# A change to a kernel

A Trainium2 kernel in Tile. Each change is traced through the code before it is run; then its result is given, and at the end why.

## The inputs

From the reference program:

~~~python
kernel_name = 'mk_cond_resid_d1_seqx_r2_324d77'
_drawn_inputs = setup_inputs
def setup_inputs(seed: int=0):
    np.random.seed(seed)
    _w = jnp.asarray
    def _rec_inputs():
        import jax
        import jax.numpy as jnp
        _rk = jax.random.key(seed)
        x = 7.22e-05 + 1 * jax.random.normal(jax.random.fold_in(_rk, 1), (16, 512, 1024), jnp.float32)
        _lenS = 512 - jax.random.randint(jax.random.fold_in(_rk, 7), (16,), 0, max(1, 512 // 4) + 1, jnp.int32)
        _lenS2 = 512 - jax.random.randint(jax.random.fold_in(_rk, 8), (16,), 0, max(1, 512 // 4) + 1, jnp.int32)
        cond_2048 = jax.random.bernoulli(jax.random.fold_in(_rk, 11), 0.5063, (16, 1024)).astype(jnp.float32)
        return (x, cond_2048)
    x, cond_2048 = _rec_inputs()
    def _L0_cond_setup():
        import jax, jax.numpy as jnp
        import numpy as np
        NH = 8
        NEG = -1e+30
        key = jax.random.key(seed)
        k1, k2, k3, k4 = jax.random.split(key, 4)
        B, D, T = (4, 512, 1024)
        x = jax.random.normal(k1, (B, D, T), dtype=jnp.float32)
        mask = jax.random.randint(k2, (B, T), 0, 2).astype(jnp.float32)
        lim = float(np.sqrt(6.0 / (D + D)))
        Wq = jax.random.uniform(k3, (D, D), dtype=jnp.float32, minval=-lim, maxval=lim)
        Wo = jax.random.uniform(k4, (D, D), dtype=jnp.float32, minval=-lim, maxval=lim)
        return {'x': x, 'mask': mask, 'Wq': Wq, 'Wo': Wo}
    _L0_cond_all = _L0_cond_setup()
    _L0_cond_in = {k: v for k, v in _L0_cond_all.items() if k in ('Wq', 'Wo')}
    del _L0_cond_all
    return {'x': x, 'cond_2048': cond_2048, 'L0_cond_Wq': _L0_cond_in['Wq'], 'L0_cond_Wo': _L0_cond_in['Wo']}
def setup_inputs(seed=0):
    import zlib
    import numpy as np
    out = dict(_drawn_inputs(seed))
    spreads = {}
    factors = {}
    for name, (base, spread) in spreads.items():
        noise = np.random.default_rng([zlib.crc32(name.encode()), seed]).standard_normal(out[name].shape)
        drawn = base * np.exp(spread * noise) if base else spread * noise
        out[name] = jnp.asarray(drawn.astype(out[name].dtype))
    for name, factor in factors.items():
        out[name] = (out[name] * factor).astype(out[name].dtype)
    return out
~~~

## The kernel

This version passes the check below. Parts that the changes do not touch are left out, as marked.

~~~python
from contextlib import ExitStack, contextmanager
import numpy as np
import concourse.bacc as bacc
import concourse.bass as bass
import concourse.tile as tile
from concourse import mybir
from concourse.bass_utils import run_bass_kernel_spmd
from concourse.masks import make_identity
F32 = mybir.dt.float32
F32R = mybir.dt.float32r
F16 = mybir.dt.float16
I32 = mybir.dt.int32
AF = mybir.ActivationFunctionType
ALU = mybir.AluOpType
AX = mybir.AxisListType
PS = bass.MemoryType.PSUM
P = 128
D = 512
T = 1024
H = 8
DK = 64
NP = H // 2
DC = D // P
TB = T // P
SCALE = 0.125
NEG = -1.0e30
C = 544
CT = C - 512
CX = 560
HG = H // 2
NB = TB + 1
NMIN = 384
MMAX = 18.0
LIFT = 15 * float(np.log(2.0))
MMIN = 2.0 ** -13
SX = 256.0
SW = 4096.0
XMAX = 32768.0
WMAX = 16384.0
HPO = 300
RATES = {"T": 1.0, "D": 0.55, "A": 0.3, "X": 0.3}
MOST = {"T": 2.0, "D": 1.3, "A": 1.1, "X": 1.0}
APART = 2.4
class Fast:
    def __init__(self, ctx, tc, x, x_nat, mask_t, wq_t, wo_t, out):
# ... lines 46 to 50 left out
        pool = lambda name, bufs, **k: ctx.enter_context(tc.tile_pool(name=name, bufs=bufs, **k))
        self.const = pool("const", 1)
        self.one = pool("one", 1)
# ... lines 54 to 56 left out
        self.S = self.ps_s.tile([P, 5 * 512], F32, tag="s", name="pss")
        self.st = {}
# ... lines 59 to 68 left out
    def sb(self, shape, dt, tag, bufs=1):
        return self.one.tile(shape, dt, tag=tag, bufs=bufs, name=tag)
    def pm(self, shape):
        return self.ps_m.tile(shape, F32, tag="m", name="pm")
    def then(self, i):
        if self.last_pe is not None:
            self.tc.add_manual_dep(i.ins, self.last_pe.name,
                                   mybir.DependencyInfo(mybir.DependencyClass.NoSync, mybir.DependencyReason.DATA),
                                   reason="products keep the order of the text")
        self.last_pe = self.pe = i.ins
        return i
    def mm(self, out, lhsT, rhs, start=True, stop=True):
        return self.then(self.nc.tensor.matmul(out, lhsT=lhsT, rhs=rhs, start=start, stop=stop))
    def tr(self, out, x, ident):
        return self.then(self.nc.tensor.transpose(out, x, ident))
    def setup(self, mask_t):
        nc, const = self.nc, self.const
        B = self.B
        fixed = self.fixed = lambda name, shape, dt=F32: const.tile(shape, dt, name=name)
# ... lines 88 to 95 left out
        def iota(name, shape, pattern, base=0, mult=0, dt=F32):
            t = fixed(name, shape, dt)
            nc.gpsimd.iota(t, pattern=pattern, base=base, channel_multiplier=mult,
                           allow_small_or_imprecise_dtypes=True)
            return t
# ... lines 101 to 107 left out
        self.row = iota("row", [P, C - NMIN], [[1, C - NMIN]], NMIN, 0)
        self.n = fixed("n", [P, B])
        self.lo = fixed("lo", [P, B, TB], F16)
        self.oht = fixed("oht", [P, B, TB, NB], F16)
        self.hit = fixed("hit", [P, B, 5])
# ... lines 113 to 123 left out
    def setup2(self):
# ... lines 125 to 136 left out
        self.big = fixed("big", [P, self.B + 2 * DC])
        self.half = fixed("half", [P, 2])
        nc.vector.tensor_tensor(self.half, self.quad[:, 0::2], self.quad[:, 1::2], ALU.add)
        self.sel, self.hm, self.tokt = {}, {}, {}
        a = self.sel[32] = fixed("sel32", [P, 2, H])
# ... lines 142 to 156 left out
        nc.vector.scalar_tensor_tensor(self.tokt[16], self.hm[16][:, 1:2], -16.0, self.tokt[32], ALU.mult, ALU.add)
    def load(self, name, c, half=None, after=None):
        if name not in self.w:
            self.w[name] = tuple(self.fixed("w" + name + k, [P, DC, D], F16) for k in "hl")
        cols = slice(0, D) if half is None else slice(half * D // 2, (half + 1) * D // 2)
        raw = self.sb([P, D], F32, "xa", 16)[:, cols]
        self.once(self.nc.sync.dma_start(out=raw, in_=self.src[name][c * P:(c + 1) * P, cols]), after)
        self.raw[name, c, half] = raw, cols
    def split(self, name, c, half=None):
        self.drip(("s", name), 0.65, lambda: self.split_now(name, c, half), "A")
    def split_now(self, name, c, half):
        nc = self.nc
        raw, cols = self.raw[name, c, half]
        hi, lo = (w[:, c, cols] for w in self.w[name])
        with self.behind(*self.exp):
            nc.scalar.activation(hi, raw, AF.Copy, scale=SW)
        nc.vector.scalar_tensor_tensor(lo, raw, SW, hi, ALU.mult, ALU.subtract)
    def order(self):
        nc, B = self.nc, self.B - 2
# ... lines 176 to 178 left out
        for j in range(TB):
            self.mm(pn, lhsT=self.on16, rhs=mh[:, :, j], start=(j == 0), stop=(j == TB - 1))
        key = self.sb([P, B], F32, "sc", 3)
        nc.vector.scalar_tensor_tensor(key, pn, 32.0, self.number, ALU.mult, ALU.add)
        more = self.sb([P, B, B], F16, "c", 5)
# ... lines 184 to 186 left out
        nc.vector.tensor_scalar(rank, rank, 2.0, None, ALU.add)
        at = self.at16
        nc.vector.tensor_tensor(at, rank.unsqueeze(1).broadcast_to([P, B, B]), self.number.unsqueeze(2).broadcast_to([P, B, B]),
                                ALU.is_equal)
        who = self.sb([P, B, B], F16, "c", 5)
        nc.vector.tensor_tensor(who, at, self.number.unsqueeze(1).broadcast_to([P, B, B]), ALU.mult)
        nc.vector.tensor_reduce(self.base, who, AX.X, ALU.add)
        nc.vector.tensor_copy(self.first_row, self.base[0:1, :])
        nc.vector.tensor_scalar(self.base, self.base, float(T), None, ALU.mult)
    def sort(self, b0, b1):
        nc, B = self.nc, self.B - 2
        n, bs = b1 - b0, slice(b0 - 2, b1 - 2)
        mh = self.sb([P, 4, TB], F16, "mhs")[:, :n]
        each = self.sb([P, n, TB, B], F16, "tmp", 2)
        nc.vector.tensor_tensor(each, self.at16[:, bs].unsqueeze(2).broadcast_to([P, n, TB, B]),
                                self.later16.rearrange("p b j -> p j b").unsqueeze(1).broadcast_to([P, n, TB, B]), ALU.mult)
        with nc.allow_low_precision(reason="one of the terms is 0 or 1, the others are 0"):
            nc.vector.tensor_reduce(mh, each, AX.X, ALU.add)
        return mh
    def active(self, b0, b1):
        nc = self.nc
        if b0:
            mh = self.sort(b0, b1)
            self.act = mh, mh
            return
        B = b1 - b0
        mb = self.sb([P, B, TB], F32, "sc", 3)
        nc.vector.tensor_scalar(mb, self.mt[:, b0:b1], 0.5, None, ALU.is_gt)
        mh = self.sb([P, B, TB], F16, "mh")
        nc.vector.tensor_copy(mh, mb)
        self.act = mb, mh
    def slots(self, b0, b1):
        nc = self.nc
        B = b1 - b0
        NC = B * TB
# ... lines 222 to 224 left out
        pr = self.pm([P, B, TB])
        self.mm(pr, lhsT=self.tri, rhs=mh, start=True, stop=False)
        for s in range(1, TB):
            self.mm(pr[:, :, s:], lhsT=self.on16, rhs=mh[:, :, :TB - s], start=False, stop=(s == TB - 1))
        pn = self.pm([P, B])
        for j in range(TB):
            self.mm(pn, lhsT=self.on16, rhs=mh[:, :, j], start=(j == 0), stop=(j == TB - 1))
        nc.vector.tensor_copy(n, pn)
        nc.vector.tensor_tensor(self.hit[:, bs], self.slot5.unsqueeze(1).broadcast_to([P, B, 5]),
# ... lines 234 to 247 left out
        nc.vector.tensor_tensor(ge, slot.unsqueeze(2).broadcast_to([P, NC, NB - 1]),
                                self.kk.unsqueeze(1).broadcast_to([P, NC, NB - 1]), ALU.is_ge)
        hi = self.sb([P, NC], F32, "tmp", 2)
        nc.vector.tensor_reduce(hi, ge, AX.X, ALU.add)
        nc.vector.scalar_tensor_tensor(self.lo[:, bs].rearrange("p b j -> p (b j)"), hi, -float(P), slot, ALU.mult, ALU.add)
        oh = self.sb([P, NC, NB], F16, "c", 5)
        nc.vector.tensor_tensor(oh, hi.unsqueeze(2).broadcast_to([P, NC, NB]),
                                self.ionb.unsqueeze(1).broadcast_to([P, NC, NB]), ALU.is_equal)
        for b in range(B):
            nc.vector.tensor_tensor(self.oht[:, b0 + b], oh[:, b * TB:(b + 1) * TB, :],
                                    self.tok.unsqueeze(2).broadcast_to([P, TB, NB]), ALU.mult)
    def facts(self, b0, b1):
        self.facts_sums(b0, b1)
        self.facts_end(b0, b1)
    def facts_sums(self, b0, b1):
        nc = self.nc
        B = b1 - b0
# ... lines 265 to 279 left out
    def facts_end(self, b0, b1):
        nc = self.nc
        B = b1 - b0
        ok = self.ok[:, b0:b1]
        t = self.sb([P, B], F32, "sc", 3)
        pe = self.pm([P, B])
        self.mm(pe, lhsT=self.on16, rhs=self.whole_masks, start=True, stop=True)
        with self.hurry():
            nc.vector.tensor_scalar(t, pe, float(T), None, ALU.is_equal)
        nc.vector.tensor_tensor(ok, ok, t, ALU.mult)
    def hot(self, b):
        nc = self.nc
        self.drip(("h", b), 1.2, lambda: self.hot_now(b))
    def hot_now(self, b):
        nc = self.nc
        ol = self.st[b]["ol"] = self.sb([P, TB, P], F16, "tmp", 2)
        lo = self.lo[:, b]
        nc.vector.tensor_tensor(ol, self.io128.unsqueeze(1).broadcast_to([P, TB, P]),
                                lo.unsqueeze(2).broadcast_to([P, TB, P]), ALU.is_equal)
    def index(self, b):
        nc = self.nc
# ... lines 301 to 304 left out
        for j in range(TB):
            self.mm(pi, lhsT=ol[:, j, :], rhs=self.oht[:, b, j, :], start=(j == 0), stop=(j == TB - 1))
        s["idx"] = self.sb([P, NB], I32, "idx", 7)
        base = float(b * T) if b < 2 else self.base[:, b - 2:b - 1]
        i = s["at"] = nc.vector.tensor_scalar(s["idx"], pi, base, None, ALU.add).ins
        with self.behind(i):
            group = self.group[b]
            if b == group[-1] and self.kept[b] > 512:
                s["tails"] = self.sb([P, 1], I32, "tails", 3)
                for k, o in enumerate(group):
                    nc.vector.tensor_copy(s["tails"][k * CT:(k + 1) * CT], self.st[o]["idx"][:CT, 4:5])
            A = s["A"] = self.wide[b]
            s["nt"] = A - 512
# ... lines 318 to 322 left out
    def behind(self, *ins):
        with ExitStack() as st:
            for i in ins:
                st.enter_context(self.tc.issue_after(i))
            yield
    def once(self, dma, after):
        if after is not None:
            self.tc.add_manual_dep(dma.ins, after.name,
                                   mybir.DependencyInfo(mybir.DependencyClass.Sync, mybir.DependencyReason.DATA),
                                   reason="other transfers come first")
    def warm(self, n):
        t = self.pm([P, P])
        for _ in range(n):
            self.mm(t, lhsT=self.on16, rhs=self.on16)
    def post(self, transfer, before=None, urgent=True):
        if self.paced:
            (self.urgent if urgent else self.spare).append([before, transfer])
        else:
            if before:
                before()
            transfer()
    def drip(self, key, cost, f, line="D", wait=0.0):
        if self.paced:
            self.lines[line].append((key, cost, f, self.now + wait))
        else:
            f()
    def pop(self, name, k=0):
        x = self.lines[name].pop(k)
        self.credit[name] -= x[1]
        x[2]()
    def need(self, key):
        for name, line in self.lines.items():
            while True:
                k = next((k for k, x in enumerate(line) if x[0] == key), None)
                if k is None:
                    break
                self.pop(name, k)
    def after(self, t):
        self.idle += t
        self.now += t
        for _ in range(self.pair):
            self.issue()
        for name, line in self.lines.items():
            self.credit[name] = min(self.credit[name] + self.rates[name] * t, MOST[name])
            while True:
                k = next((k for k, x in enumerate(line) if x[3] <= self.now), None)
                if k is None or line[k][1] > self.credit[name]:
                    break
                self.pop(name, k)
    def issue(self):
        line = self.urgent or self.spare
        if self.paced and self.pair == 1 and self.idle < (APART if len(self.urgent) + len(self.spare) < self.many else APART / 2):
            return
        if line:
            self.idle = 0.0
            before, transfer = line.pop(0)
            if before:
                before()
            transfer()
        if self.spare and self.spare[0][0]:
            self.spare[0][0]()
            self.spare[0][0] = None
    def rows(self, idx, tile):
        n = idx.shape[0]
        with self.behind(*self.pool):
            dma = self.nc.gpsimd.indirect_dma_start(out=tile[:n], out_offset=None, in_=self.x,
                                                    in_offset=bass.IndirectOffsetOnAxis(ap=idx, axis=0))
        self.once(dma, self.beat)
        self.pool = [dma.ins]
        return tile
    def gather(self, b, j):
        self.post(lambda: self.gather_now(b, j))
    def gather_now(self, b, j):
        s = self.st[b]
        if j < 4:
            s["xa"].append(self.rows(s["idx"][:, j:j + 1], self.sb([P, D], F32, "xa", 16)))
        else:
            s["xt"] = self.rows(s["idx"][:s["A"] - 512, 4:5], self.sb([P, D], F32, "xt"))
    def start(self, b):
        s = self.st[b] = {"xa": [], "hl": [], "v": [], "c": [], "xm": [], "ps": {}, "edge": {}, "parts": []}
        s["ms2"] = self.sb([P, 2 * DC], F32, "ms2", 2)
    def load_half(self, b, k, after=None):
        c, h = k // 2, k % 2
        t = self.sb([P, T // 2], F32, *((("xm", 2), ("ub", 3), ("xi", 4), ("xi", 4))[k // 2 if b < 2 else 0]))
        self.once(self.nc.sync.dma_start(out=t, in_=self.x_nat[b, c * P:(c + 1) * P, h * T // 2:(h + 1) * T // 2]), after)
        self.st[b]["xm"].append(t)
    def sum_half(self, b, k):
        self.drip(("m", b), 1.0, lambda: self.sum_now(b, k), "A")
    def sum_now(self, b, k):
        s = self.st[b]
        with self.behind(*self.exp):
            self.nc.scalar.activation(s["xm"][k], s["xm"][k], AF.Copy, accum_out=s["ms2"][:, k:k + 1])
    def load_all(self, b, c, after=None):
        if c == 0:
            self.st[b]["row"] = self.nc.values_load(self.first_row[0:1, b - 2:b - 1], engines=[mybir.EngineType.SP], min_val=0,
                                                    max_val=self.B - 1, skip_runtime_bounds_check_because="a rank's batch is one of all")
        t = self.sb([P, T], F32, "xm", 2)
        src = self.x_nat[bass.ds(self.st[b]["row"], 1), c * P:(c + 1) * P, :].rearrange("o p t -> (o p) t")
        self.once(self.nc.sync.dma_start(out=t, in_=src), after)
        self.st[b]["xm"].append(t)
    def hurry(self):
        return self.tc.high_priority(offset=HPO)
    def xsplit(self, b, dst, src, scaled=False):
        nc = self.nc
        xh, xl = self.X[b % 2][:, :DC], self.X[b % 2][:, DC:]
        with self.hurry():
            if scaled:
                nc.vector.tensor_copy(xh[dst], src)
                nc.vector.tensor_tensor(xl[dst], src, xh[dst], ALU.subtract)
            else:
                self.last_xa = nc.scalar.activation(xh[dst], src, AF.Copy, scale=SX).ins
                self.last_xs = nc.vector.scalar_tensor_tensor(xl[dst], src, SX, xh[dst], ALU.mult, ALU.subtract).ins
    def range_x(self, b, c):
        self.drip(("r", b), 0.65, lambda: self.range_now(b, c))
    def range_now(self, b, c):
        nc, s = self.nc, self.st[b]
        if c == 0:
            s["top4"] = self.sb([P, DC], F32, "top4", 2)
        self.once(nc.vector.tensor_reduce(s["top4"][:, c:c + 1], self.X[b % 2][:, c, :s["A"] + 1], AX.X, ALU.max, apply_absolute_value=True),
                  self.beat)
        if c == DC - 1:
            nc.vector.tensor_reduce(self.big[:, b:b + 1], s["top4"], AX.X, ALU.max)
    def range_w(self, name, c):
        self.drip(("w", name), 0.65, lambda: self.range_w_now(name, c))
    def range_w_now(self, name, c):
        k = self.B + DC * "qo".index(name) + c
        self.once(self.nc.vector.tensor_reduce(self.big[:, k:k + 1], self.w[name][0][:, c, :], AX.X, ALU.max, apply_absolute_value=True),
                  self.beat)
    def ranges(self):
        nc, B = self.nc, self.B
        ok = self.sb([P, B + 2 * DC], F16, "okr")
        nc.vector.tensor_scalar(ok[:, :B], self.big[:, :B], XMAX, None, ALU.is_le)
        nc.vector.tensor_scalar(ok[:, B:], self.big[:, B:], WMAX, None, ALU.is_le)
        pe = self.pm([P, B + 2 * DC])
        self.mm(pe, lhsT=self.on16, rhs=ok)
        least = self.sb([P, 1], F32, "okl")
        nc.vector.tensor_reduce(least, pe, AX.X, ALU.min)
        nc.vector.tensor_scalar(least, least, float(P), None, ALU.is_equal)
        nc.vector.tensor_scalar(self.ok, self.ok, least, None, ALU.mult)
    def xt(self, b, k):
        nc, s = self.nc, self.st[b]
        A = s["A"]
# ... lines 465 to 467 left out
        if k == 3:
            self.drip(("x", b), 0.1, lambda: self.mean_x(b), "X", 5.0)
        if n:
            x = s["xa"][k] if k < 4 else s["xt"]
            if b == 0:
                if k > 2:
# ... lines 474 to 482 left out
            else:
                self.drip(("x", b), 0.9, lambda: self.turn_x(b, k, n, x), "X")
    def turn_x(self, b, k, n, x):
        nc, s = self.nc, self.st[b]
        hs = s["hs"][:n, k:k + 1]
        t = self.sb([P, 2, D], F16, "v16" if b == 1 and k in (2, 3) else "xs", 2)
        with self.behind(*self.exp):
            nc.scalar.activation(t[:n, 0], x[:n], AF.Copy, scale=hs)
        nc.vector.scalar_tensor_tensor(t[:n, 1], x[:n], hs, t[:n, 0], ALU.mult, ALU.subtract)
        nc.sync.dma_start(out=self.X[b % 2][:, :, k * P:k * P + n], in_=t[:n].rearrange("p k d -> p (k d)"), transpose=True)
    def mean_x(self, b):
        self.need(("m", b))
        nc, s = self.nc, self.st[b]
        A = s["A"]
# ... lines 497 to 500 left out
        if b < 2:
            with self.behind(s["at"]):
                nc.vector.tensor_tensor(ms, m[:, :, 0], m[:, :, 1], ALU.add)
        nc.vector.tensor_scalar(ms, ms if b < 2 else s["ms2"][:, :DC], SX / T, None, ALU.mult)
        self.xsplit(b, (slice(None), slice(None), A), ms, True)
    def query(self, b, e, g):
        nc, s = self.nc, self.st[b]
        A = s["A"]
        if e == 0 and g == 0:
            self.need(("x", b))
        if g == 0:
            s["hl"].append(self.sb([P, 2, CX], F16, "hl", 6))
            if e == 0:
                s["mq"] = self.sb([P, DC], F32, "mq", 3)
        hl = s["hl"][e]
        cols = slice(0, A // 2) if g == 0 else slice(A // 2, A + 2)
        pq = self.pm([P, A // 2 + 2])[:, :cols.stop - cols.start]
# ... lines 518 to 520 left out
        for c in range(DC):
            for w, xx in ((wh, xh), (wh, xl), (wl, xh)):
                self.beat = self.mm(pq, lhsT=w[:, c, e * P:(e + 1) * P], rhs=xx[:, c, cols], start=(k == 0), stop=(k == 3 * DC - 1)).ins
                k += 1
        with self.hurry():
            nc.scalar.activation(hl[:, 0, cols], pq, AF.Copy, scale=1.0 / (SX * SW))
            nc.vector.scalar_tensor_tensor(hl[:, 1, cols], pq, 1.0 / (SX * SW), hl[:, 0, cols], ALU.mult, ALU.subtract)
        self.after(1.36)
        if g:
            nc.vector.tensor_tensor(s["mq"][:, e:e + 1], hl[:, 0, A:A + 1], hl[:, 1, A:A + 1], ALU.add)
            if e == DC - 1:
                nc.vector.tensor_scalar(s["mq"], s["mq"], SX, None, ALU.mult)
    def value(self, b, e):
        nc, s = self.nc, self.st[b]
        hl = s["hl"][e]
        if e == 0:
            s["sd"] = self.sb([P, DC, H], F32, "sd", 2)
        v = self.sb([P, 4, P], F32, "v", 7)
        if b == 0:
            pv = self.pm([P, 4, P])
            for k in range(4):
                for t in range(2):
                    self.mm(pv[:, k, :], lhsT=hl[:, t, k * P:(k + 1) * P], rhs=self.id16, start=(t == 0), stop=(t == 1))
            nc.scalar.copy(v, pv)
        else:
            t = self.sb([P, 2, 4, P], F16, "v16", 2)
            for k in range(2):
                nc.sync.dma_start(out=t[:, k], in_=hl[:, k, :512], transpose=True)
            s["parts"].append(t)
            s["v"].append(v)
            self.value_sum(b, e)
            return
        s["v"].append(v)
        self.squares(b, e)
    def value_sum(self, b, e):
        s = self.st[b]
        def add():
            self.once(self.nc.vector.tensor_tensor(s["v"][e], s["parts"][e][:, 0], s["parts"][e][:, 1], ALU.add), self.beat)
        def square_after():
            self.need(("va", b, e))
            with self.behind(*self.exp):
                self.squares(b, e)
        self.drip(("va", b, e), 0.65, add, "D", 5.5)
        self.drip(("v", b, e), 0.65, square_after, "A", 7.0)
    def squares(self, b, e):
        nc, s = self.nc, self.st[b]
        v = s["v"][e]
        sq = self.sb([P, 4 * P], F32, "tmp", 2)
        nc.scalar.activation(sq, v.rearrange("p k d -> p (k d)"), AF.Square)
        nc.vector.tensor_reduce(s["sd"][:, e, :], sq.rearrange("p (k d) -> p k d", d=DK), AX.X, ALU.add)
    def tails(self, b, es):
        nc, s = self.nc, self.st[b]
        A, n = s["A"], s["nt"]
        if not n:
            return
        if "tk" not in s:
            s["tk"] = self.sb([P, NP * 4 * CT], F16, "tk", 2)[:, :NP * 4 * n].rearrange("p (e t n) -> p e t n", e=NP, t=2)
            s["vt"] = self.sb([P, NP, P], F16, "vt", 2)
            s["sdt"] = self.sb([P, NP, 2], F32, "sdt", 2)
            s["hitt"] = self.sb([P, 1], F32, "hitt", 3)
            nc.vector.tensor_tensor(s["hitt"], self.tokt[n], self.n[:, b:b + 1], ALU.is_lt)
        for e in es:
            self.drip(("t", b), 0.6, lambda e=e: self.tail(b, e))
    def tail(self, b, e):
        nc, s = self.nc, self.st[b]
        A, n = s["A"], s["nt"]
        edge = s["edge"][e] = self.sb([P, 4, 2 * (C - 512)], F16, "edge", 5)[:, :, :2 * n].rearrange("p (h t) n -> p h t n", h=2)
        for h, at in enumerate((A - 2 * n, 0)):
            nc.vector.tensor_scalar(edge[:, h], s["hl"][e][:, :, at:at + 2 * n], self.half[:, h:h + 1], None, ALU.mult)
        nc.vector.tensor_tensor(s["tk"][:, e].rearrange("p t (h n) -> p t h n", h=2),
                                s["hl"][e][:, :, 512:512 + n].unsqueeze(2).broadcast_to([P, 2, 2, n]),
                                self.half.unsqueeze(1).unsqueeze(3).broadcast_to([P, 2, 2, n]), ALU.mult)
    def tail_value(self, b, es):
        nc, s = self.nc, self.st[b]
        n = s["nt"]
        if not n:
            return
        self.need(("t", b))
        pv = self.pm([P, len(es), P])
        for k, e in enumerate(es):
            for u in range(CT // n):
                self.mm(pv[u * 4 * n:(u + 1) * 4 * n, k, :], lhsT=s["tk"][:, e].rearrange("p t n -> p (t n)"), rhs=self.id16)
        g = slice(es[0], es[-1] + 1)
        nc.scalar.copy(s["vt"][:, g], pv)
        sq = self.sb([P, NP, P], F32, "tmp", 2)[:, :len(es)]
        nc.vector.tensor_tensor(sq, s["vt"][:, g], s["vt"][:, g], ALU.mult)
        t = self.sb([P, NP], F32, "sdu", 2)[:, :len(es)]
        nc.vector.tensor_reduce(t, sq, AX.X, ALU.add)
        nc.vector.tensor_tensor(s["sdt"][:, g], t.unsqueeze(2).broadcast_to([P, len(es), 2]),
                                self.hm[n].unsqueeze(1).broadcast_to([P, len(es), 2]), ALU.mult)
    def peaks(self, b, es):
        nc, s = self.nc, self.st[b]
        for e in es:
            self.need(("v", b, e))
        g = slice(es[0], es[-1] + 1)
        sm = self.smcol[:, 2 * es[0]:2 * es[-1] + 2].rearrange("p (e h) -> p e h", h=2)
        nc.vector.tensor_reduce(sm, s["sd"][:, g, :].rearrange("p e (k h) -> p e h k", h=2), AX.X, ALU.max)
        if s["nt"]:
            nc.vector.tensor_tensor(sm, sm, s["sdt"][:, g], ALU.max)
    def top(self, b, es):
        nc, s = self.nc, self.st[b]
        pt = self.pm([P, P])
        self.tr(pt, self.smcol, self.ident)
        m = s["m"] = self.sb([P, 1], F32, "m", 2)
        with self.hurry():
            nc.vector.tensor_reduce(m, pt, AX.X, ALU.max)
    def bottom(self, b, es):
        nc, s = self.nc, self.st[b]
        hs = slice(2 * es[0], 2 * es[-1] + 2)
        w = hs.stop - hs.start
        pb = self.pm([P, H])
        self.mm(pb, lhsT=s["m"].broadcast_to([P, P]), rhs=self.ident[:, :H])
        if "nm" not in s:
            s["nm"] = self.sb([P, H + 2], F32, "nm", 3)
            s["corr"] = self.sb([P, H + 2], F32, "corr", 3)
        nm = s["nm"]
        with self.hurry():
            s["top"] = nc.vector.tensor_scalar(nm[:, hs], pb[:, hs], -SCALE, LIFT, ALU.mult, ALU.add).ins
        last, nt = hs.stop == H, s["nt"]
        if last and nt:
            j = 2 if nt == CT else 1
            t = self.sb([P, 2, H], F32, "nq", 2)[:, :j]
            with self.hurry():
                nc.vector.tensor_tensor(t, self.sel[nt], nm[:, :H].unsqueeze(1).broadcast_to([P, j, H]), ALU.mult)
                nc.vector.tensor_reduce(nm[:, H:H + j], t, AX.X, ALU.add)
        okm = self.sb([P, H], F32, "okm")[:, :w]
        nc.vector.tensor_scalar(okm, nm[:, hs], LIFT - MMAX, None, ALU.is_ge)
        nc.vector.scalar_tensor_tensor(okm, nm[:, hs], LIFT - MMIN, okm, ALU.is_le, ALU.mult)
        ok1 = self.sb([P, 1], F32, "ok1")
        nc.vector.tensor_reduce(ok1, okm, AX.X, ALU.min)
        nc.vector.tensor_tensor(self.ok[:, b:b + 1], self.ok[:, b:b + 1], ok1, ALU.mult)
        if last:
            corr = s["corr"][:, :H + (0 if not nt else j)]
            self.drip(("c", b), 0.3, lambda: self.padding(b, corr, nm[:, :H + (0 if not nt else j)]), "A", 4.0)
    def padding(self, b, corr, nm):
        with self.behind(*self.exp):
            self.nc.scalar.activation(corr, nm, AF.Exp)
        self.nc.vector.tensor_scalar(corr, corr, self.npad[:, b:b + 1], None, ALU.mult)
    def pieces(self, off, A):
        cut = -(-off // 512) * 512
        if cut == off:
            cut += 512
        return [(0, min(A, cut - off))] + ([(cut - off, A)] if cut - off < A else [])
    def sums(self, b):
        s = self.st[b]
        if "z" not in s:
            s["z"] = self.sb([P, H, 4], F32, "z", 2)
            s["zt"] = self.sb([P, 2], F32, "zt", 2)
    def scores(self, b, p, half, between=None):
        nc, s = self.nc, self.st[b]
        A = s["A"]
        self.sums(b)
        hl = s["hl"][p]
        n = 2 * s["nt"]
        start = {(0, 0): 0, (1, 0): A, (0, 1): 2560 - 2 * A, (1, 1): 2560 - A} if n else {(k, h): (2 * h + k) * A for k in range(2) for h in range(2)}
        rows = slice(0, DK), slice(DK, P)
        terms = (0, 0), (0, 1), (1, 0)
        block = lambda k: slice((2 * half + k) * P, (2 * half + k + 1) * P)
        for h in range(2 if n else 0):
            o = 1024 if h == 0 else 1536 - n
            for m, (t, u) in enumerate(terms):
                self.mm(self.S[:, o:o + n], lhsT=hl[:, t, block(1 - h)], rhs=s["edge"][p][:, h, u, :], start=(m == 0), stop=(m == 2))
        first = [(0, 0, 512), (1, 0, 512 - n // 2)] + ([(0, 512, A)] if n else [])
        for k, x, y in first:
            for m, (t, u) in enumerate(terms):
                for h, (j, lo, hi) in enumerate(((k, x, y), (1 - k, A - y, A - x))):
                    o = start[j, h]
                    self.beat = self.mm(self.S[:, o + lo:o + hi], lhsT=hl[rows[h], t, block(j)], rhs=hl[rows[h], u, lo:hi],
                                        start=(m == 0), stop=(m == 2)).ins
        if between:
            between()
        self.exp = []
        for k in range(2):
            for h in range(2):
                i = 2 * half + k
                t = self.sb([P, C], F32, "p", 12)[:, :A]
                o = start[k, h]
                self.exp = [nc.scalar.activation(t, self.S[:, o:o + A], AF.Exp, bias=s["nm"][:, 2 * p + h:2 * p + h + 1], scale=SCALE,
                                                 accum_out=s["z"][:, 2 * p + h, i:i + 1]).ins]
                s["ps"][p, i, h] = t
        self.after(1.7 if b else 4.0)
    def tail_scores(self, b):
        nc, s = self.nc, self.st[b]
        A, n = s["A"], s["nt"]
        if not n:
            return
        self.sums(b)
        w = 2 * n
        per = P // w
        for j in range(NP // per):
            o = 1024 * j + 512 - A // 2
            for x, y in self.pieces(o, A):
                for m, (t, u) in enumerate(((0, 0), (0, 1), (1, 0))):
                    for r in range(per):
                        e = j * per + r
                        self.beat = self.mm(self.S[r * w:(r + 1) * w, o + x:o + y], lhsT=s["tk"][:, e, t, :], rhs=s["hl"][e][:, u, x:y],
                                            start=(m == 0), stop=(m == 2)).ins
        for j in range(NP // per):
            o = 1024 * j + 512 - A // 2
            t = self.sb([P, C], F32, "p", 12)[:, :A]
            nc.scalar.activation(t, self.S[:, o:o + A], AF.Exp, bias=s["nm"][:, H + j:H + j + 1], scale=SCALE,
                                 accum_out=s["zt"][:, j:j + 1])
            self.drip(("th", b), 1.0, lambda j=j, t=t: self.tail_halves(b, j, t), "T", 1.0 + 0.9 * j)
    def tail_halves(self, b, j, t):
        nc, s = self.nc, self.st[b]
        A, n = s["A"], s["nt"]
        w = 2 * n
        per = P // w
        th = self.sb([P, 2, C], F16, "th", 2)[:, :, :A]
        nc.vector.tensor_copy(th[:, 0], t)
        nc.vector.tensor_tensor(th[:, 1], t, th[:, 0], ALU.subtract)
        runs = NP // per
        if j == 0:
            s["td"] = self.dram.tile([runs, P, 2, A], F16, tag="td%d" % A, name="td")
        nc.sync.dma_start(out=s["td"][j], in_=th)
    def tail_spread(self, b):
        nc, s = self.nc, self.st[b]
        A, n = s["A"], s["nt"]
# ... lines 739 to 742 left out
        s["pt"] = self.sb([P, NP, C], F16, "pt")
        if n == CT:
            s["pu"] = self.sb([P, NP, C], F16, "pu")[:DK]
            low = s["pu"][:, :, :A]
# ... lines 747 to 752 left out
    def attend(self, b, p):
        nc, s = self.nc, self.st[b]
        A, nt = s["A"], s["nt"]
        CH = A // 2
# ... lines 757 to 761 left out
        def leave(g):
            with self.hurry():
                nc.scalar.copy(c[:, g * CH:(g + 1) * CH], po[g])
        for g in range(2):
            cols = slice(g * CH, (g + 1) * CH)
            po.append(self.pm([P, CH]))
            for i in range(4):
                for k in range(2):
                    self.mm(po[g][k * DK:(k + 1) * DK], lhsT=s["v"][p][:, i, k * DK:(k + 1) * DK], rhs=s["ps"][p, i, k][:, cols],
                            start=(i == 0), stop=(i == 3 and not nt))
            if not nt:
                leave(g)
            self.after(2.0)
        n = min(6 * nt, P)
        parts = [("pt", n)] + [("pu", DK)] * (nt == CT) if nt else []
        for k, (name, rows) in enumerate(parts):
            end = k == len(parts) - 1
            for g in range(2):
                self.mm(po[g], lhsT=s["vt"][:rows, p], rhs=s[name][:rows, p, g * CH:(g + 1) * CH], start=False, stop=end)
                if end:
                    leave(g)
        s["c"].append(c)
    def recip_sums(self, b, es):
        nc, s = self.nc, self.st[b]
        self.need(("c", b))
        nt, corr = s["nt"], s["corr"]
        lo, hi = 2 * es[0], 2 * es[-1] + 2
        r = self.rcol[:, 4 * lo:4 * hi]
        m = r.rearrange("p (h k) -> p h k", k=4)
        with self.hurry():
            nc.vector.tensor_tensor(m, s["z"][:, lo:hi, :], corr[:, lo:hi].unsqueeze(2).broadcast_to([P, hi - lo, 4]), ALU.subtract)
            j = 0
            if nt and hi == H:
                j = 2 if nt == CT else 1
                nc.vector.tensor_tensor(self.rcol[:, 32:32 + j], s["zt"][:, :j], corr[:, H:H + j], ALU.subtract)
            q = self.rcol[:, 4 * lo:4 * hi + j]
            nc.vector.tensor_scalar(q, q, 1e-35, 1.0 / SX, ALU.max, ALU.mult)
            nc.vector.reciprocal(q, q)
            nc.vector.tensor_tensor(m, m, self.hit[:, b, :4].unsqueeze(1).broadcast_to([P, hi - lo, 4]), ALU.mult)
            if j:
                t = self.rcol[:, 32:32 + j]
                nc.vector.tensor_tensor(t, t, s["hitt"].broadcast_to([P, j]), ALU.mult)
    def recip_rows(self, b, es):
        nc, s = self.nc, self.st[b]
        A, nt = s["A"], s["nt"]
# ... lines 807 to 811 left out
        rd = self.dram.tile([34, P], F32, tag="rd", name="rd")
# ... lines 813 to 825 left out
    def recip_last(self, b, p):
        s = self.st[b]
        self.recip_sums(b, [p])
        r = self.pm([P, 512])
        for i in range(4):
            for k in range(2):
                c = 4 * (2 * p + k) + i
                self.mm(r[k * DK:(k + 1) * DK, i * P:(i + 1) * P], lhsT=self.rcol[:, c:c + 1].broadcast_to([P, DK]), rhs=self.ident)
        s.setdefault("rp", {})[p] = r
        paced, self.paced = self.paced, False
        self.norm(b, p)
        self.paced = paced
    def norm(self, b, p):
        nc, s = self.nc, self.st[b]
        group = self.group[b]
        k = b - group[0]
        o = k * CT
        if p == 0:
            over = b == self.B - 1
            s["ch"] = self.sb([P, NP, 512], F16, "pt" if over else "ch")
            s["cl"] = self.sb([P, NP, 512], F16, "pu" if over else "cl")
            if self.kept[b] > 512:
# ... lines 848 to 851 left out
                th, tl = s["ct"]
                k += len(group) * CT
                nc.vector.tensor_copy(th[:, :, k], s["mq"])
                nc.vector.tensor_tensor(tl[:, :, k], s["mq"], th[:, :, k], ALU.subtract)
        self.drip(("n", b, p), 0.9, lambda: self.norm_scale(b, p))
        self.drip(("n", b, p), 1.1, lambda: self.norm_split(b, p, o))
    def norm_scale(self, b, p):
        nc, s = self.nc, self.st[b]
        A = s["A"]
        c = s["c"][p]
        if A < self.kept[b]:
            nc.vector.tensor_copy(c[:, A:], s["mq"][:, p:p + 1].broadcast_to([P, C - A]))
        self.once(nc.vector.tensor_tensor(c[:, :A], c[:, :A], s["rp"][p] if "rp" in s else s["rb"][:, p, :A], ALU.mult), self.beat)
        nc.vector.scalar_tensor_tensor(c[:, NMIN:A], s["nh"], s["mq"][:, p:p + 1], c[:, NMIN:A], ALU.mult, ALU.add)
    def norm_split(self, b, p, o):
        nc, s = self.nc, self.st[b]
        c = s["c"][p]
        ch, cl = s["ch"][:, p, :], s["cl"][:, p, :]
        self.once(nc.vector.tensor_copy(ch, c[:, :512]), self.beat)
        nc.vector.tensor_tensor(cl, c[:, :512], ch, ALU.subtract)
        if self.kept[b] > 512:
            th, tl = (t[:, p, o:o + CT] for t in s["ct"])
            nc.vector.tensor_copy(th, c[:, 512:])
            nc.vector.tensor_tensor(tl, c[:, 512:], th, ALU.subtract)
    def product(self, ch, cl, cols, po=None, es=range(DC)):
        if po is None:
            po = self.pm([P, D])
        self.need(("s", "o"))
        wh, wl = self.w["o"]
        for e in es:
            for k, (a, w) in enumerate(((ch, wh), (ch, wl), (cl, wh))):
                self.beat = self.mm(po[:cols.stop - cols.start], lhsT=a[:, e, cols], rhs=w[:, e, :],
                                    start=(e == 0 and k == 0), stop=(e == DC - 1 and k == 2)).ins
        return po
    def plus(self, x, po):
        self.nc.vector.scalar_tensor_tensor(x, po, 1.0 / (SX * SW), x, ALU.mult, ALU.add)
    def project(self, b, i, *part):
        s = self.st[b]
        for p in range(NP):
            self.need(("n", b, p))
        po = self.product(s["ch"], s["cl"], slice(i * P, (i + 1) * P), *part)
        x = s["xa"][i]
        with self.hurry():
            self.plus(x, po)
        self.after(2.6)
        self.scatter(s["idx"][:, i:i + 1], x)
    def late(self, b, j, tag="xi", bufs=4):
        s = self.st[b]
        self.post(lambda: self.late_now(s, b, j, *(("xg", 1) if j == 4 else (tag, bufs))), urgent=j == 4)
    def late_now(self, s, b, j, tag, bufs):
        idx = s["tails"][:len(self.group[b]) * CT] if j == 4 else s["idx"][:P if j < 8 else T - self.kept[b] - 3 * P, j:j + 1]
        s.setdefault("xi", {})[j] = self.rows(idx, self.sb([P, D], F32, tag, bufs)), idx
    def project_tail(self, b, *part):
# ... lines 905 to 907 left out
        group = self.group[b]
        n = len(group) * CT
        m = n + len(group)
        po = self.product(*s["ct"], slice(0, m), *part)
# ... lines 912 to 918 left out
    def project_means(self, b):
# ... lines 920 to 922 left out
        m = self.sb([P, 2, NP, n], F16, "um")
        for k, o in enumerate(group):
            mq = self.st[o]["mq"]
            nc.vector.tensor_copy(m[:, 0, :, k], mq)
# ... lines 927 to 931 left out
    def spread(self, group, rows):
        nc = self.nc
        ud = self.dram.tile([len(group), D], F32, tag="ud", name="ud")
        for k, row in enumerate(rows):
            nc.sync.dma_start(out=ud[k:k + 1, :], in_=row)
        for k, o in enumerate(group):
            ub = self.st[o]["ub"] = self.sb([P, D], F32, "ub", 3)
            nc.sync.dma_start(out=ub, in_=ud[k:k + 1, :].broadcast_to([P, D]))
    def rest(self, b, j):
        s = self.st[b]
        def add():
            x, idx = s["xi"][j]
            n = idx.shape[0]
            self.once(self.nc.vector.tensor_tensor(x[:n], x[:n], s["ub"][:n], ALU.add), self.beat)
        def leave():
            x, idx = s["xi"][j]
            self.scatter_now(idx, x[:idx.shape[0]])
        self.post(leave, add, False)
    def scatter(self, idx, x):
        self.post(lambda: self.scatter_now(idx, x))
    def scatter_now(self, idx, x):
        with self.behind(*(() if self.pool and self.pool[0] in self.scatters else self.pool)):
            dma = self.nc.gpsimd.indirect_dma_start(out=self.out, out_offset=bass.IndirectOffsetOnAxis(ap=idx, axis=0),
                                                    in_=x, in_offset=None)
        self.once(dma, self.beat)
        i = dma.ins
        self.tc.declare_no_dep(i, group="scatter", reason="the slots of all batches are different rows")
        self.tc.add_to_no_dep_group("scatter", i)
        self.scatters.append(i)
        self.pool = [i]
# ... lines 962 to 974 left out
    def run(self, flag):
        B = self.B
        ALL, LOW, HIGH = [0, 1, 2, 3], [0, 1], [2, 3]
        self.group = {}
        ends = list(range(B - 3, -1, -3))[::-1] + [B - 1]
        tails, rests = {}, {}
        for i, e in enumerate(ends):
            g = list(range(ends[i - 1] + 1 if i else 0, e + 1))
            for k, b in enumerate(g):
                self.group[b] = g
                rests.setdefault(min(e + 1 + (k if e < B - 3 else k // 2), B - 1), []).append(b)
# ... lines 986 to 1000 left out
        for k in range(2 * DC):
            self.sum_half(0, k)
        with self.behind(self.st[0]["at"]):
            for c in range(DC):
                self.split("q", c, 0)
# ... lines 1006 to 1032 left out
        self.value(0, 1)
        sums = lambda k: [self.sum_half(1, j) for j in (k, k + 1)]
        sums(0)
        self.tails(0, LOW)
# ... lines 1037 to 1055 left out
        L = lambda f, *a: lambda: f(*a)
        Q = lambda n, e, g: L(self.query, n, e, g)
        for b in range(B + 1):
# ... lines 1059 to 1087 left out
            if b:
                fill[0] += [L(self.drip, ("pt", b), 0.1, L(self.tail_spread, b), "T", 2.0)]
            for p in range(3):
                fill[2 * p + 2].insert(0, L(self.attend, b, p))
            after = [[], []]
            free = [("xm", 2)] * 2 + [("xs", 2)] * 2
            if n < B:
                if b in tails:
                    fill[0] += [L(self.late, o, 4)]
                    fill[5] += [L(self.project_tail, o)]
                for k, x in enumerate(rests.get(b, [])):
                    places = [("xi", 4)] * 4, free
                    fill[6 * k] += [L(self.late, x, j, *places[k][j - 5]) for j in range(5, 9)]
                    after[k] += [L(self.rest, x, j) for j in range(5, 9)]
                V = lambda e: L(self.value, n, e)
# ... lines 1103 to 1150 left out
            elif b:
                P_ = [L(self.project, o, i) for i in range(4)]
# ... lines 1153 to 1178 left out
        bad = self.const.tile([1, 1], F32, name="bad")
        self.nc.vector.tensor_reduce(bad, self.ok[0:1, :], AX.X, ALU.add)
        self.nc.vector.tensor_scalar(flag, bad, -1.0, float(B), ALU.mult, ALU.add)
def general_batch(tc, pools, consts, b, x, mask, out):
# ... lines 1183 to 1186 left out
    xt = big.tile([P, TB, D], F32, name="g_xt")
    nc.sync.dma_start(out=xt, in_=x[bs].rearrange("o (j p) d -> p (o j) d", p=P))
    cm = big.tile([P, T], F32, name="g_cm")
    nc.scalar.dma_start(out=cm, in_=mask[bs].broadcast_to([P, T]))
    rm = small.tile([P, TB], F32, name="g_rm")
    with nc.allow_non_contiguous_dma(reason="mask by token"):
        nc.scalar.dma_start(out=rm, in_=mask[bs].rearrange("o (j p) -> p (o j)", p=P))
    neg = big.tile([P, T], F32, name="g_neg")
    nc.vector.tensor_scalar(neg, cm, -1.0, -NEG, ALU.add, ALU.mult)
    xT = big.tile([P, DC, T], F32, name="g_xT")
    for c in range(DC):
        for g in range(2):
            pt = ps_t.tile([P, 4, P], F32, name="g_pt")
# ... lines 1200 to 1202 left out
    qT = big.tile([P, DC, T], F32, name="g_qT")
    for e in range(DC):
        for g in range(2):
            pq = ps_o.tile([P, 512], F32, name="g_po")
# ... lines 1207 to 1210 left out
    v = big.tile([P, TB, D], F32, name="g_v")
    for j in range(TB):
        pt = ps_t.tile([P, 4, P], F32, name="g_pt")
# ... lines 1214 to 1216 left out
    for i in range(TB):
        ctx = wrk.tile([P, D], F32, name="g_ctx")
        for h in range(H):
            r0, e = (h % 2) * DK, h // 2
            ps = ps_s.tile([P, T], F32, name="g_ps")
# ... lines 1222 to 1224 left out
            lg = wrk.tile([P, T], F32, name="g_lg")
# ... lines 1226 to 1228 left out
            mx = small.tile([P, 1], F32, name="g_mx")
            nc.vector.tensor_reduce(mx, lg, AX.X, ALU.max)
            nmx = small.tile([P, 1], F32, name="g_nmx")
            nc.vector.tensor_scalar(nmx, mx, -1.0, None, ALU.mult)
            z = small.tile([P, 1], F32, name="g_z")
            p = wrk.tile([P, T], F32, name="g_p")
            nc.scalar.activation(p, lg, AF.Exp, bias=nmx, scale=1.0, accum_out=z)
            rz = small.tile([P, 1], F32, name="g_rz")
            nc.vector.reciprocal(rz, z)
            pT = wrk.tile([P, TB, P], F32, name="g_pT")
            for g in range(2):
                pt = ps_t.tile([P, 4, P], F32, name="g_pt")
# ... lines 1241 to 1243 left out
            pc = ps_o.tile([P, DK], F32, name="g_pc")
# ... lines 1245 to 1248 left out
        cT = wrk.tile([P, 4, P], F32, name="g_cT")
        pt = ps_t.tile([P, 4, P], F32, name="g_pt")
# ... lines 1251 to 1253 left out
        po = ps_o.tile([P, 512], F32, name="g_po")
        for e in range(DC):
            nc.tensor.matmul(po, lhsT=cT[:, e, :], rhs=wo[:, e, :], start=(e == 0), stop=(e == DC - 1))
        ot = wrk.tile([P, D], F32, name="g_ot")
        nc.vector.tensor_tensor(ot, po, xt[:, i, :], ALU.add)
        nc.sync.dma_start(out=out[bs, i * P:(i + 1) * P, :].rearrange("o p d -> (o p) d"), in_=ot)
def general(tc, x, mask, wq_t, wo_t, out, B):
# ... lines 1261 to 1263 left out
    with ExitStack() as c:
        pool = lambda name, bufs, **k: c.enter_context(tc.tile_pool(name=name, bufs=bufs, **k))
# ... lines 1266 to 1268 left out
        ident = k.tile([P, P], F32, name="g_ident")
        make_identity(nc, ident)
        wq = k.tile([P, DC, D], F32, name="g_wq")
        nc.sync.dma_start(out=wq, in_=wq_t.rearrange("(c p) e -> p c e", p=P))
        wo = k.tile([P, DC, D], F32, name="g_wo")
# ... lines 1274 to 1276 left out
def attention_kernel(tc, x, x_nat, mask_t, mask, wq_t, wo_t, out):
    nc = tc.nc
    B = x.shape[0] // T
    with tc.tile_pool(name="flag", bufs=1) as fp:
        flag = fp.tile([1, 1], I32, name="flag")
# ... lines 1282 to 1285 left out
        with tc.If(bad > 0):
            first = nc.vector.memset(flag, 0)
            for i in fast.scatters:
                tc.add_manual_dep(first.ins, i.name, mybir.DependencyInfo(mybir.DependencyClass.Sync, mybir.DependencyReason.DATA),
                                  reason="the rows are written again")
            general(tc, x, mask, wq_t, wo_t, out, B)
def arrays_of(x, cond_2048, L0_cond_Wq, L0_cond_Wo):
    B = x.shape[0]
    return {
        "x_in": np.ascontiguousarray(np.transpose(x, (0, 2, 1))).reshape(B * T, D),
        "x_nat_in": np.ascontiguousarray(x),
        "mask_t_in": np.ascontiguousarray(np.transpose(cond_2048.reshape(B, TB, P), (2, 0, 1))),
        "mask_in": np.ascontiguousarray(cond_2048),
        "wq_in": np.ascontiguousarray(np.transpose(L0_cond_Wq)),
        "wo_in": np.ascontiguousarray(np.transpose(L0_cond_Wo)),
    }
def kernel(x, cond_2048, L0_cond_Wq, L0_cond_Wo):
    nc = bacc.Bacc("TRN2", target_bir_lowering=False, num_devices=1, dynamic_dma_scratch_size=4096)
    arrays = arrays_of(x, cond_2048, L0_cond_Wq, L0_cond_Wo)
    aps = [nc.dram_tensor(n, a.shape, mybir.dt.from_np(a.dtype), kind="ExternalInput").ap() for n, a in arrays.items()]
    out = nc.dram_tensor("y_out", arrays["x_in"].shape, F32, kind="ExternalOutput").ap()
    with tile.TileContext(nc) as tc:
        attention_kernel(tc, *aps, out)
    r = run_bass_kernel_spmd(nc, [arrays], core_ids=[0])
    B, d, t = x.shape
    return np.ascontiguousarray(np.transpose(r.results[0]["y_out"].reshape(B, t, d), (0, 2, 1)))
~~~

## The check

Each version is built for the chip and then run in the instruction-level simulator with its race detector on. The run must end, and the outputs must be finite and agree with the reference within bounds. A version can fail by a data race, a semaphore race, a deadlock, NaN or inf, wrong values, a read of memory that it has not written, or a refusal by the build. The simulator fills memory that was never written with NaN and refuses most reads of bytes that still belong to an earlier tile. Tile gives a tile its slot at its first write; tiles of one tag take their slots in the order in which the code first writes them, while other ready work may be reordered; a deadlock over slots is found when the kernel is built.

## Change 1, to the kernel above

~~~diff
--- before.py
+++ after.py
@@ -399,7 +399,7 @@
         else:
             s["xt"] = self.rows(s["idx"][:s["A"] - 512, 4:5], self.sb([P, D], F32, "xt"))
     def start(self, b):
-        s = self.st[b] = {"xa": [], "hl": [], "v": [], "c": [], "xm": [], "ps": {}, "edge": {}, "parts": []}
+        s = self.st[b] = {"xa": [], "hl": [], "v": [], "c": [], "xm": [], "ps": {}, "parts": []}
         s["ms2"] = self.sb([P, 2 * DC], F32, "ms2", 2)
     def load_half(self, b, k, after=None):
         c, h = k // 2, k % 2
@@ -580,13 +580,10 @@
             s["hitt"] = self.sb([P, 1], F32, "hitt", 3)
             nc.vector.tensor_tensor(s["hitt"], self.tokt[n], self.n[:, b:b + 1], ALU.is_lt)
         for e in es:
-            self.drip(("t", b), 0.6, lambda e=e: self.tail(b, e))
+            self.drip(("t", b), 0.35, lambda e=e: self.tail(b, e))
     def tail(self, b, e):
         nc, s = self.nc, self.st[b]
         A, n = s["A"], s["nt"]
-        edge = s["edge"][e] = self.sb([P, 4, 2 * (C - 512)], F16, "edge", 5)[:, :, :2 * n].rearrange("p (h t) n -> p h t n", h=2)
-        for h, at in enumerate((A - 2 * n, 0)):
-            nc.vector.tensor_scalar(edge[:, h], s["hl"][e][:, :, at:at + 2 * n], self.half[:, h:h + 1], None, ALU.mult)
         nc.vector.tensor_tensor(s["tk"][:, e].rearrange("p t (h n) -> p t h n", h=2),
                                 s["hl"][e][:, :, 512:512 + n].unsqueeze(2).broadcast_to([P, 2, 2, n]),
                                 self.half.unsqueeze(1).unsqueeze(3).broadcast_to([P, 2, 2, n]), ALU.mult)
@@ -676,14 +673,11 @@
         rows = slice(0, DK), slice(DK, P)
         terms = (0, 0), (0, 1), (1, 0)
         block = lambda k: slice((2 * half + k) * P, (2 * half + k + 1) * P)
-        for h in range(2 if n else 0):
-            o = 1024 if h == 0 else 1536 - n
+        full = ((0, 0, 512), (1, A - 512, A)), ((1, 0, 512 - n // 2), (0, n, A))
+        rim = ((1, 512 - n // 2, A), (1, 0, n // 2)), ((0, 512, A), (0, 0, n))
+        for two in [full[0], rim[0], full[1], rim[1]] if n else full:
             for m, (t, u) in enumerate(terms):
-                self.mm(self.S[:, o:o + n], lhsT=hl[:, t, block(1 - h)], rhs=s["edge"][p][:, h, u, :], start=(m == 0), stop=(m == 2))
-        first = [(0, 0, 512), (1, 0, 512 - n // 2)] + ([(0, 512, A)] if n else [])
-        for k, x, y in first:
-            for m, (t, u) in enumerate(terms):
-                for h, (j, lo, hi) in enumerate(((k, x, y), (1 - k, A - y, A - x))):
+                for h, (j, lo, hi) in enumerate(two):
                     o = start[j, h]
                     self.beat = self.mm(self.S[:, o + lo:o + hi], lhsT=hl[rows[h], t, block(j)], rhs=hl[rows[h], u, lo:hi],
                                         start=(m == 0), stop=(m == 2)).ins
~~~

### Trace

1. The diff, hunk by hunk.
   - `start`: the per-batch dict loses `"edge"`.
   - `tails`: the cost of each `tail` drip on line D goes from 0.6 to 0.35. This moves text positions only.
   - `tail`: the F16 tile of tag `edge` (5 bufs) and its two masked writes through `self.half` go. The `tk` write stays.
   - `scores`: the K=128 edge products into `self.S` go. All products are now 64-row ones, in the order `full[0], rim[0], full[1], rim[1]` (or `full` when `n` is 0). The touched memory is the 5 banks of `self.S`.

2. Names. Does a printed line still read `s["edge"]`? The only printed readers were the removed product and the removed write. `A` in `tail` is now unused, which is harmless. `self.half` is still read by the `tk` product. The bodies of `attend` and `tail_spread` are partly left out, and no printed line there names `edge`. This closes on the printed text.

3. Coverage with A=544. `nt`=32, so `n`=64 in `scores`. The starts are (0,0)=0, (1,0)=544, (0,1)=2560-1088=1472, (1,1)=2016. A bank is 512 fp32 columns, so the banks are 0: 0-511, 1: 512-1023, 2: 1024-1535, 3: 1536-2047, 4: 2048-2559.
   - `full[0]`: h=0, j=0, 0:512 gives columns 0-511, bank 0. h=1, j=1, 32:544 gives 2048-2559, bank 4.
   - `rim[0]`: h=0, j=1, 480:544 gives 1024-1087, bank 2. h=1, j=1, 0:32 gives 2016-2047, bank 3.
   - `full[1]`: h=0, j=1, 0:480 gives 544-1023, bank 1. h=1, j=0, 64:544 gives 1536-2015, bank 3.
   - `rim[1]`: h=0, j=0, 512:544 gives 512-543, bank 1. h=1, j=0, 0:64 gives 1472-1535, bank 2.
   
   Each (j, h) block gets all 544 columns once, and no product crosses a bank.

4. Coverage with A=528. `n`=32 and the starts are 0, 528, 1504, 2032. `full[0]` h=1 covers 16:528, columns 2048-2559. `rim[0]` writes 1024-1055 and 2032-2047. `full[1]` writes 528-1023 and 1536-2031. `rim[1]` writes 512-527 and 1504-1535. The banks are the same as in step 3. With A=512, `n`=0 and `full` is ((0,0,512),(1,0,512)), ((1,0,512),(0,0,512)), which matches the old `first` expansion.

5. Values. The old edge operand was `hl` times a 0/1 half mask over K=128, taken at `A - 2 * n` (480 with `nt`=32) for h=0 and at 0 for h=1. The new operands are `hl[rows[h], u, 480:544]` and `hl[rows[h], u, 0:64]`, with `block(1)` and `block(0)`. The three terms are unchanged, so the sums agree. F16 operands on both sides starting at partition 0 or 64 are legal, as the existing products show by their shape, and output partitions are 0-127.

6. Accumulation bits. `start=(m == 0)` clears the bits of the whole bank. Does one open group lose its bits to another? Inside a pair the loop over `m` interleaves the two h groups, with bank pairs (0,4), (2,3), (1,3), (1,2). The two members are never in one bank. Pairs are finished before the next begins, so bank 3's `rim[0]` group has had m=2 before `full[1]` clears it. Only bits go, data stays. The second use of banks 1, 2 and 3 is safe in the same way.

7. Row tiles. `rows[0]` starts at partition 0 and `rows[1]` at 64, so h=0 and h=1 are different row tiles of the array. Which row tiles write each bank now?
   - Bank 0: h=0. Bank 1: h=0 (`full[1]`, `rim[1]`). Bank 3: h=1 (`rim[0]`, `full[1]`). Bank 4: h=1.
   - Bank 2: h=0 by `rim[0]`, columns 1024-1087, and h=1 by `rim[1]`, columns 1472-1535.
   
   In the version before, bank 2 was written only by the K=128 edge products, which occupy all rows. Every row-tiled product stayed in banks 0, 1 (h=0) or 3, 4 (h=1). The removed zero-masked operand is what kept bank 2 free of two row tiles. The new code puts both into one bank and all 128 partitions, hence into the same quadrants.

8. What orders the two bank-2 groups? Between `rim[0]` h=0, m=2 and `rim[1]` h=1, m=0 come `rim[0]` h=1 m=2, the six `full[1]` products and `rim[1]` h=0 m=0. All are row-tiled. `self.mm` passes through `then`, whose dependency is `DependencyClass.NoSync`: it fixes the order of the text and emits no wait. Tile's deps likewise give two TensorE instructions only queue order. The Trainium skill's PSUM page says different row tiles may not access one bank at once and leaves the synchronisation to software.

9. Counter-test: does distance suffice? The skill's TensorE page reports that MATMULs start and end in program order. `rim[1]` h=1 follows three products of 480 columns on its own rows, while the last `rim[0]` h=0 product streams 64 columns and is followed on rows 0-63 by three of 480. On the chip an overlap in time is therefore very unlikely. A detector that judges by simulated time would stay silent. One that asks for a full-array product or a wait between different row tiles in one bank would report the pair, since neither exists. The old full-row edge products met such a demand.

10. Across calls and halves. After the products, the `Exp` activations read `self.S[:, o:o + A]`. Blocks (1,0) and (0,1) both touch bank 2, so the next half's `rim[0]` waits for the ScalarE reads through Tile's bank tracking, and those reads waited for `rim[1]`. That crossing is synchronised. `tail_scores` takes 1024*j+512-A/2, and its K=128 products use all rows. The open pair is only the one inside one `scores` call.

11. The cheaper drip. `tail` pops earlier on line D, so later D entries can move forward. `tk`, 2 bufs, is allocated in `tails`, and `tail_value` still calls `self.need(("t", b))`. `va` entries also carry a time gate of 5.5 and `v` has 7 slots, four per batch. A cycle needs a `v` write placed before the last printed reader `attend(b-1, 0)`. The schedule of `run` is partly left out, so this cannot be traced exactly. The removed `edge` tag takes one slot chain away. No printed line shows a cycle.

12. Uninitialised reads. `hl[..., :A]` is written by `query` for both halves, with cols up to A+2, and it was already read by the old `full` products and edge writes. Nothing new is unwritten.

13. Weighing. Values, coverage, accumulation bits and names hold. The riskiest new access is `rim[1]` h=1 in bank 2 after `rim[0]` h=0 in the same bank, with only NoSync order between two row tiles. It arises in every `scores` call with `n` > 0, on every schedule. The many products in between make a real overlap improbable, which leaves considerable room for a pass. The lack of any ordering that counts across row tiles makes a reported PSUM bank conflict the somewhat likelier forecast.

Verdict before the run: it fails with a data race (chance of passing: 42 in 100).

### Result

The version failed with a data race.

~~~text
PsumBankConflict: PSUM bank conflict (core 0): PE WRITE(pss_73) and the earlier PE WRITE(pss_73) both use PSUM bank 2, partitions 0-31, and nothing orders them: the earlier instruction is PE instruction #586 and engine PE is only synchronized with PE instructions through #547. PSUM collision: two Tensor Engine matmuls from different row tiles (stationary operands at SBUF partitions 0 and 64, tiling mode 64x128) write the same PSUM bank quadrant (partitions 0-127 and 0-127) without ordering. The PE array runs different row tiles of one tiling mode concurrently; on trn2 this is NRT error 1004 (PSUM_COLLISION) at 4 or more fp32 columns per matmul and silently wrong sums at 1-2 columns.
Prior Instruction I-791 :  PE Matmult out=[dt.float32@pss_73_set+1024:[[2560, 128], [1, 64]]] in=[dt.float16@hl_463_set+480:[[1120, 64], [1, 64]], dt.float16@hl_463_set+688:[[1120, 64], [1, 128]]] start_tensor_calc=False stop_tensor_calc=True tile_size=(64, 128) tile_position=(0, 0) ldweights=False 
Current Instruction I-800 :  PE Matmult out=[dt.float32@pss_73_set+1472:[[2560, 128], [1, 64]]] in=[dt.float16@hl_463_set+71680:[[1120, 64], [1, 64]], dt.float16@hl_463_set+71680:[[1120, 64], [1, 128]]] start_tensor_calc=True stop_tensor_calc=False tile_size=(64, 128) tile_position=(64, 0) ldweights=False 
~~~

## Trying a fix

Steps 7 and 8 found it: instruction I-791 is `rim[0]` h=0 at column 1024, row tile 0, and I-800 is `rim[1]` h=1 at 1472, row tile 64, both in bank 2. The repair tried here puts a real completion wait between #586 and I-800.

~~~diff
--- before.py
+++ after.py
@@ -682,4 +682,8 @@
                     self.beat = self.mm(self.S[:, o + lo:o + hi], lhsT=hl[rows[h], t, block(j)], rhs=hl[rows[h], u, lo:hi],
                                         start=(m == 0), stop=(m == 2)).ins
+            if two is rim[0]:
+                o = start[1, 0] + A
+                with self.hurry():
+                    nc.vector.tensor_copy(self.S[:, o - 1:o], self.S[:, o - 1:o])
         if between:
             between()
~~~

The copy of column 1087 (1055 with A=528) onto itself reads what `rim[0]` h=0 wrote, on all 128 partitions. Bank tracking then makes `rim[1]` h=1 wait for VectorE, and hence for those products. The copy changes neither value nor bits and takes no slot. Open risks are a wait that bank tracking leaves out between disjoint columns, and a hidden slot cycle from the cheaper drip; both look small. Chance of passing: 82 in 100.

The patched version passed the check.

The pass confirms that a VectorE access to bank 2 puts a counted wait between the two row tiles; the patched version was not run on a chip. This cures the fault. `rim[1]` h=1 and the TensorE work queued behind it now wait for the copy, so that possible overlap is given up, and each `scores` call with tails gains a VectorE instruction. The rest of change 1 stands.

## Why change 1 failed

The deciding rule is the message's, and the Trainium skill's PSUM page agrees: different row tiles may not access one bank at the same time, and software must synchronize them. Before the change, wherever `n` > 0, `scores` filled bank 2 with full-array products alone.

The hazard class is real on trn2. Whether this pair overlaps in time on a chip was not tried. Matmuls start and complete in program order, and three products of 480 columns (496 with A=528) on the later matmul's own rows come first, so an overlap looks unlikely but is not excluded.

The trace in hindsight. The forecast was right. Steps 7 and 8 decided it: two row tiles in bank 2, and only NoSync between them.

Step 7 is false in "bank 2 was written only by the K=128 edge products": `tail_scores` at A=544, j=1 starts at 1024+512-272=1264 and writes 1264-1535 there, also with K=128. It is false as well, for A=512, in "Every row-tiled product stayed in banks 0, 1 (h=0) or 3, 4 (h=1)": with `n` = 0 block (0,1) starts at 2*512=1024, so h=1 fills bank 2 with 64-row products, before and after the change. That is one row tile alone in the bank, so the finding stands.

Step 9 left open whether distance satisfies the detector; the result settles that it does not. Step 11 rests on left-out lines of `run`, but its slot question is closed: a deadlock over slots is found when the kernel is built, and the failing version was built and reached the race detector.

To carry over. When full-array matmuls are replaced by row-tiled ones, list for each PSUM bank which row tiles write it. Two different row tiles of one tiling mode in one bank and quadrant need a synchronization between them, and issue order with other row-tiled products in between does not count as one for this checker.
